# A change to a kernel

A Trainium2 kernel in Tile for eight cores. Each change is traced through the code before it is run; then its result is given, and at the end why.

## The inputs

From the reference program:

~~~python
kernel_name = 'mk_conv_attn_hybrid_d2_conv_nhwc768_r4_fec9df'
~~~

The reference program's inputs, by name, type and shape, before any split over the cores:

~~~text
x: bfloat16 [4, 16, 16, 192]
L0_conv_gate_w: bfloat16 [8, 192]
L0_conv_fc1_w: bfloat16 [8, 512, 192]
L0_conv_fc1_b: bfloat16 [8, 512]
L0_conv_fc2_w: bfloat16 [8, 192, 512]
L0_conv_fc2_b: bfloat16 [8, 192]
L0_conv_w1_w: bfloat16 [512, 192]
L0_conv_w1_b: bfloat16 [512]
L0_conv_w3_w: bfloat16 [512, 192]
L0_conv_w3_b: bfloat16 [512]
L0_conv_w2_w: bfloat16 [192, 512]
L0_conv_w2_b: bfloat16 [192]
L1_attn_w_qkv: bfloat16 [576, 192]
L1_attn_w_out: bfloat16 [192, 192]
L1_attn_b_out: bfloat16 [192]
L1_ffn_w_gate: bfloat16 [192, 16]
L1_ffn_expert_bias: bfloat16 [16]
L1_ffn_wg: bfloat16 [16, 192, 384]
L1_ffn_wu: bfloat16 [16, 192, 384]
L1_ffn_wd: bfloat16 [16, 384, 192]
L1_ffn_swg: bfloat16 [192, 384]
L1_ffn_swu: bfloat16 [192, 384]
L1_ffn_swd: bfloat16 [384, 192]
~~~

## The kernel

This version passes the check below.

~~~python
import numpy as np
import ml_dtypes
from concourse import mybir
import concourse.bass as bass
from concourse.libnrt import PhysicalAddress
from concourse.masks import make_identity
from concourse.replica_groups import get_dma_mask_from_physical, logical_to_physical_core_id
F32 = mybir.dt.float32
BF = mybir.dt.bfloat16
HF = mybir.dt.float16
ACT = mybir.ActivationFunctionType
ALU = mybir.AluOpType
AX = mybir.AxisListType
PE_POOL = mybir.EngineType.Pool
GROUPS = [list(range(8))]
LN2_A, LN2_B = 1.1142578125, 0.6220703125
def input_shard_spec():
    b = ("core_a", "core_b")
    return {
        "x": (b, None, None, None),
        "L0_conv_fc1_w": ("hbm", None, None),
        "L0_conv_fc1_b": ("hbm", None),
        "L0_conv_fc2_w": ("hbm", None, None),
        "L0_conv_fc2_b": ("hbm", None),
        "L0_conv_w1_w": ("hbm", None),
        "L0_conv_w1_b": ("hbm",),
        "L0_conv_w3_w": ("hbm", None),
        "L0_conv_w3_b": ("hbm",),
        "L0_conv_w2_w": (None, "hbm"),
    }
PLAN = (
    "e1 D0 m2 e2 v0 D1 m3 x0 D2 e3 T0 m4 x1 c0 f2 D3 e4 T1 P0 m5 x2 c1 f2 D4 e5 T2 P1 c2 f2 D5 x3 T3 P2 c3 f2 x4 T4 P3 c4 f2"
    " P4 n0 f3 x5 T5 c5 P5 n1"
)
def pair_matrices():
    m = np.zeros((64, 2, 128), np.float32)
    for p in range(64):
        for q in range(128):
            if p // 2 == (q % 64) // 2:
                m[p, 0, q] = 0.5
                m[p, 1, q] = 0.5 if p % 2 == 0 else -0.5
    return m
def kernel(tc, ins, outs):
    nc = tc.nc
    same = (np.arange(128)[:, None] % 32) == (np.arange(128)[None, :] % 32)
    mask_np = np.concatenate([same * 1.0, same * -LN2_B], 1).astype(np.float16)
    pm_dram = nc.inline_tensor(pair_matrices().reshape(64, 256))
    mask_dram = nc.inline_tensor(mask_np)
    with tc.sbuf_pool(name="sb", bufs=1) as sb, tc.sbuf_pool(name="rot", bufs=3) as rot:
        rcv = sb.tile([128, 2, 2, 192], F32, name="rcv")
        oall = sb.tile([128, 8, 192], BF, name="oall")
        warm = sb.tile([128, 512], BF, name="warm")
        nc.vector.memset(warm[:], 0.0)
        nc.vector.memset(oall[:], 0.0)
        with tc.collective(
            replica_groups=GROUPS, shared_outs=[rcv[:], oall[:]], sems=2
        ) as cc:
            with tc.manual_schedule():
                body(tc, nc, cc, sb, rot, ins, outs, rcv, oall, pm_dram, mask_dram, warm)
def body(tc, nc, cc, sb, rot, ins, outs, rcv, oall, pm_dram, mask_dram, warm):
    V, S, T, G = nc.vector, nc.scalar, nc.tensor, nc.gpsimd
    x16 = sb.tile([128, 2, 192], BF, name="x16")
    nc.sync.dma_start(
        out=x16[:], in_=ins["x"].rearrange("o h w c -> (o h w) c").rearrange("(p j) c -> p j c", j=2)
    )
    w13 = sb.tile([128, 2, 2, 192], BF, name="w13")
    S.dma_start(out=w13[:, 0], in_=ins["L0_conv_w1_w"].rearrange("(p i) c -> p i c", i=2))
    S.dma_start(out=w13[:, 1], in_=ins["L0_conv_w3_w"].rearrange("(p i) c -> p i c", i=2))
    pm = sb.tile([64, 2, 128], F32, name="pm")
    nc.sync.dma_start(out=pm[:], in_=pm_dram[:, :].rearrange("p (a b) -> p a b", a=2))
    w2a = sb.tile([128, 256], BF, name="w2a")
    w2b = sb.tile([64, 256], BF, name="w2b")
    S.dma_start(out=w2a[:], in_=ins["L0_conv_w2_w"][0:128, :])
    S.dma_start(out=w2b[:], in_=ins["L0_conv_w2_w"][128:192, :])
    S.preload_act_table(ACT.Gelu)
    wf1 = sb.tile([128, 4, 4, 192], BF, name="wf1")
    wf2a = sb.tile([128, 4, 512], BF, name="wf2a")
    wf2b = sb.tile([128, 2, 512], BF, name="wf2b")
    b1 = sb.tile([128, 4, 4], BF, name="b1")
    f1w, f2w = ins["L0_conv_fc1_w"], ins["L0_conv_fc2_w"]
    for pr in range(2):
        es = slice(2 * pr, 2 * pr + 2)
        for e in (2 * pr, 2 * pr + 1):
            nc.sync.dma_start(out=wf1[:, e], in_=f1w[e].rearrange("(p i) c -> p i c", i=4))
        nc.sync.dma_start(out=wf2a[:, es], in_=f2w[es, 0:128, :].rearrange("e c i -> c e i"))
        for a in range(2):
            nc.sync.dma_start(out=wf2b[64 * a : 64 * a + 64, pr], in_=f2w[2 * pr + a, 128:192, :])
    ident = sb.tile([128, 128], BF, name="ident")
    make_identity(nc, ident[:])
    mhalf = sb.tile([128, 1], F32, name="mhalf")
    G.memset(mhalf[:], -0.5)
    epst = sb.tile([128, 1], F32, name="epst")
    G.memset(epst[:], 1e-5)
    waug = sb.tile([128, 2, 5], HF, name="waug")
    G.memset(waug[:], 0.5)
    pid = G.partition_id()
    gw = sb.tile([8, 192], BF, name="gw")
    G.dma_start(out=gw[0:4], in_=ins["L0_conv_gate_w"][bass.ds((pid % 2) * 4, 4), :])
    G.dma_start(out=gw[4:8], in_=ins["L0_conv_gate_w"][bass.ds(4 - (pid % 2) * 4, 4), :])
    b13 = sb.tile([128, 2, 2], BF, name="b13")
    G.dma_start(out=b13[:, 0], in_=ins["L0_conv_w1_b"].rearrange("(p i) -> p i", i=2))
    G.dma_start(out=b13[:, 1], in_=ins["L0_conv_w3_b"].rearrange("(p i) -> p i", i=2))
    identh = sb.tile([128, 128], HF, name="identh")
    V.tensor_copy(out=identh[:], in_=ident[:])
    identl = sb.tile([128, 128], HF, name="identl")
    V.tensor_scalar(out=identl[:], in0=ident[:], scalar1=LN2_A, scalar2=None, op0=ALU.mult)
    def tr2(out, lo, hi=None, ident=ident):
        hi = lo if hi is None else hi
        p = lo.shape[0]
        T.transpose(out[0:64], lo, ident[0:p, 0:p])
        T.transpose(out[64:128], hi, ident[0:p, 0:p])
    z = sb.tile([128, 2, 192], F32, name="z")
    wqkT = sb.tile([128, 3, 2, 8, 32], BF, name="wqkT")
    vv = sb.tile([128, 2, 12, 17], HF, name="vv")
    wvT = sb.tile([128, 3, 96], BF, name="wvT")
    woT = sb.tile([96, 2, 192], BF, name="woT")
    with tc.psum_pool(name="psA", bufs=2) as pa:
        def dummies(n, ps):
            for _ in range(n):
                T.matmul(ps[:, 0:512], lhsT=warm[:, 0:128], rhs=warm[:], start=True, stop=True)
        dps = pa.tile([128, 512], F32, name="dps", tag="o")
        dummies(5, dps)
        gps = pa.tile([128, 4], F32, name="gps", tag="o")
        xTl = pa.tile([64, 3, 256], BF, name="xTl", tag="fb")
        for k in range(3):
            for j in range(2):
                T.transpose(xTl[:, k, j * 128 : j * 128 + 128], x16[:, j, k::3], ident[:])
        xTp = pa.tile([128, 3, 256], BF, name="xTp", tag="fa")
        for k in range(3):
            for j in range(2):
                tr2(xTp[:, k, j * 128 : j * 128 + 128], x16[:, j, k::3])
        st6 = sb.tile([64, 2, 6], F32, name="st6")
        mv = sb.tile([64, 2], F32, name="mv")
        xflat = xTl[:].rearrange("p k t -> p (k t)")
        for h in range(2):
            V.bn_stats(out=st6[:, h, :], in_=xflat[:, 384 * h : 384 * h + 384])
        V.bn_aggr(out=mv[:], in_=st6[:].rearrange("p a b -> p (a b)"))
        def tr_batch(items):
            ps = pa.tile([128, 8, 128], BF, name="tps", tag="tp")
            for n, a in enumerate(items):
                if isinstance(a, tuple):
                    tr2(ps[:, n, :], *a)
                else:
                    T.transpose(ps[:, n, :], a, ident[:])
            return ps
        def pk(ap, k):
            return ap.rearrange("p a c -> p (a c)")[:, k::3]
        w13T = sb.tile([128, 2, 3, 128], BF, name="w13T")
        ps = tr_batch([pk(w13[:, g], k) for g in range(2) for k in range(3)])
        S.copy(out=w13T[:].rearrange("p g k c -> p (g k) c"), in_=ps[:, 0:6, :])
        T.matmul(gps[:, 1:2], lhsT=pm[:, 0, :], rhs=epst[0:64], start=True, stop=False, skip_group_check=True)
        T.matmul(gps[:, 0:2], lhsT=pm[:, 0, :], rhs=mv[:, 0:2], start=False, stop=True, skip_group_check=True)
        T.matmul(gps[:, 2:3], lhsT=pm[:, 1, :], rhs=mv[:, 0:1], start=False, stop=True, skip_group_check=True)
        gr = sb.tile([128, 1], F32, name="gr")
        gs = sb.tile([128, 3], F32, name="gs")
        V.tensor_copy(out=gs[:], in_=gps[:, 0:3])
        V.scalar_tensor_tensor(out=gr[:], in0=gs[:, 2:3], scalar=gs[:, 2:3], in1=gs[:, 1:2], op0=ALU.mult, op1=ALU.add)
        rs = sb.tile([128, 1], F32, name="rs")
        G.tensor_tensor(out=rs[:], in0=gr[:], in1=mhalf[:], op=ALU.pow)
        G.dma_start(out=b1[:], in_=ins["L0_conv_fc1_b"].rearrange("e (p i) -> p e i", i=4))
        bb = sb.tile([5, 192], BF, name="bb")
        G.dma_start(out=bb[0:4], in_=ins["L0_conv_fc2_b"][:, :])
        G.dma_start(out=bb[4:5], in_=ins["L0_conv_w2_b"][:].unsqueeze(0))
        maskt = sb.tile([128, 256], HF, name="maskt")
        G.dma_start(out=maskt[:], in_=mask_dram[:, :])
        bo = sb.tile([128, 192], BF, name="bo")
        G.dma_start(out=bo[:], in_=ins["L1_attn_b_out"][:].partition_broadcast(128))
        wgt = sb.tile([64, 3, 16], BF, name="wgt")
        G.dma_start(out=wgt[:], in_=ins["L1_ffn_w_gate"].rearrange("(p k) e -> p k e", k=3))
        eb = sb.tile([128, 16], BF, name="eb")
        G.dma_start(out=eb[:], in_=ins["L1_ffn_expert_bias"][:].partition_broadcast(128))
        G.memset(wqkT[:], 0.0)
        G.memset(vv[:, :, :, 16:17], 1.0)
        f1T = sb.tile([128, 4, 6, 128], BF, name="f1T")
        f2T = sb.tile([128, 4, 4, 192], BF, name="f2T")
        def ev(eng, out, in_):
            if eng is S:
                S.copy(out=out, in_=in_)
            else:
                V.tensor_copy(out=out, in_=in_)
        def prep1(x, e):
            ps = tr_batch([pk(wf1[:, x, 2 * i : 2 * i + 2], k) for i in range(2) for k in range(3)])
            ev(e, f1T[:, x], ps[:, 0:6])
        def prep3(pr, e):
            es = slice(2 * pr, 2 * pr + 2)
            ps = tr_batch([wf2b[:, pr, ic::4] for ic in range(4)])
            ev(e, f2T[:, es, :, 128:192], ps[:, 0:4, :].rearrange("p i (e c) -> p e i c", e=2))
        def prep4(pr, e):
            es = slice(2 * pr, 2 * pr + 2)
            ps = tr_batch([wf2a[:, e_, ic::4] for e_ in (2 * pr, 2 * pr + 1) for ic in range(4)])
            ev(e, f2T[:, es, :, 0:128], ps[:].rearrange("p (e i) c -> p e i c", e=2))
        prep1(0, S)
        w2T = sb.tile([128, 2, 192], BF, name="w2T")
        gwT = sb.tile([64, 3, 8], BF, name="gwT")
        ps = pa.tile([128, 512], BF, name="tps2", tag="o")
        for ic in range(2):
            T.transpose(ps[:, 192 * ic : 192 * ic + 128], w2a[:, ic::2], ident[:])
            T.transpose(ps[:, 192 * ic + 128 : 192 * ic + 192], w2b[:, ic::2], ident[0:64, 0:64])
        prep1(1, S)
        for k in range(3):
            T.transpose(ps[0:64, 384 + 8 * k : 392 + 8 * k], gw[:, k::3], ident[0:8, 0:8])
        dps = pa.tile([128, 512], F32, name="dps2", tag="fb")
        dummies(5, dps)
        xnT = sb.tile([128, 3, 256], HF, name="xnT")
        for k in range(3):
            V.tensor_scalar(
                out=xnT[:, k, :], in0=xTp[:, k, :], scalar1=gs[:, 0:1], scalar2=rs[:],
                op0=ALU.subtract, op1=ALU.mult,
            )
        V.tensor_copy(out=gwT[:].rearrange("p a c -> p (a c)"), in_=ps[0:64, 384:408])
        V.tensor_copy(out=w2T[:].rearrange("p a c -> p (a c)"), in_=ps[:, 0:384])
        hs = sb.tile([128, 2, 256], HF, name="hs")
        pgu = [pa.tile([128, 2, 256], F32, name=f"pgu{a}", tag="f" + "ab"[a]) for a in range(2)]
        for g in range(2):
            for k in range(3):
                for a in range(2):
                    T.matmul(pgu[a][:, g], lhsT=w13T[64 * a : 64 * a + 64, g, k], rhs=xnT[64 * a : 64 * a + 64, k],
                             start=(k == 0), stop=(k == 2))
        lgp = pa.tile([128, 2, 8], F32, name="lgp", tag="o")
        for j in range(2):
            for k in range(3):
                T.matmul(
                    lgp[:, j, :], lhsT=xnT[0:64, k, j * 128 : j * 128 + 128], rhs=gwT[:, k, :],
                    start=(k == 0), stop=(k == 2),
                )
        gg = sb.tile([128, 2, 256], HF, name="gg")
        for ic in range(2):
            S.activation(out=gg[:, ic], in_=pgu[ic][:, 0], func=ACT.Gelu, bias=b13[:, 0, ic : ic + 1])
        hh = [sb.tile([128, 4, 256], HF, name=f"hh{e}") for e in range(4)]
        def fc1(e):
            pp = [pa.tile([128, 2, 256], F32, name=f"pf{a}", tag="f" + "ab"[a]) for a in range(2)]
            for i in range(2):
                for k in range(3):
                    for a in range(2):
                        T.matmul(
                            pp[a][:, i], lhsT=f1T[64 * a : 64 * a + 64, e, i * 3 + k],
                            rhs=xnT[64 * a : 64 * a + 64, k], start=(k == 0), stop=(k == 2),
                        )
            return pp
        def gelu(e, pp):
            for i in range(2):
                for a in range(2):
                    ic = 2 * i + a
                    S.activation(out=hh[e][:, ic], in_=pp[a][:, i], func=ACT.Gelu, bias=b1[:, e, ic : ic + 1])
        w8 = sb.tile([128, 2, 8], F32, name="w8")
        pos = {}
        def fc2(e, acc=True):
            po = pos[e] = pa.tile([128, 2, 192], F32, name="po", tag="o")
            for j in range(2):
                for ic in range(4):
                    T.matmul(po[:, j], lhsT=hh[e][:, ic, j * 128 : j * 128 + 128], rhs=f2T[:, e, ic],
                             start=(ic == 0), stop=(ic == 3))
            if acc:
                fc2_acc(e)
        def fc2_acc(e):
            po = pos.pop(e)
            for j in range(2):
                V.scalar_tensor_tensor(
                    out=z[:, j], in0=po[:, j], scalar=w8[:, j, e : e + 1], in1=z[:, j],
                    op0=ALU.mult, op1=ALU.add,
                )
        lg = sb.tile([128, 2, 8], F32, name="lg")
        V.tensor_copy(out=lg[:], in_=lgp[:])
        pp0 = fc1(0)
        m8 = sb.tile([128, 2, 8], F32, name="m8")
        nm = sb.tile([128, 2], F32, name="nm")
        th = sb.tile([128, 2, 8], F32, name="th")
        ge = sb.tile([128, 2, 8], F32, name="ge")
        for j in range(2):
            V.max(out=m8[:, j, :], in_=lg[:, j, :])
        for j in range(2):
            V.tensor_scalar(out=nm[:, j : j + 1], in0=m8[:, j, 0:1], scalar1=m8[:, j, 1:2], scalar2=-0.5,
                            op0=ALU.add, op1=ALU.mult)
        for j in range(2):
            V.tensor_scalar(out=ge[:, j], in0=lg[:, j], scalar1=m8[:, j, 1:2], scalar2=0.5,
                            op0=ALU.is_ge, op1=ALU.mult)
        for ic in range(2):
            V.scalar_tensor_tensor(
                out=hs[:, ic], in0=pgu[ic][:, 1], scalar=b13[:, 1, ic : ic + 1], in1=gg[:, ic],
                op0=ALU.add, op1=ALU.mult,
            )
        gelu(0, pp0)
        for j in range(2):
            S.activation(out=th[:, j, :], in_=lg[:, j, :], func=ACT.Tanh, bias=nm[:, j : j + 1], scale=1.0)
        prep3(0, V)
        prep4(0, V)
        pp1 = fc1(1)
        gelu(1, pp1)
        for j in range(2):
            V.scalar_tensor_tensor(out=w8[:, j], in0=th[:, j], scalar=1.0, in1=ge[:, j], op0=ALU.add, op1=ALU.mult)
        V.tensor_copy(out=waug[:, :, 0:4], in_=w8[:, :, 0:4])
        prep1(2, V)
        po = pa.tile([128, 2, 192], F32, name="po", tag="o")
        for j in range(2):
            for ic in range(2):
                T.matmul(po[:, j], lhsT=hs[:, ic, j * 128 : j * 128 + 128], rhs=w2T[:, ic],
                         start=(ic == 0 and j == 0), stop=False, skip_group_check=True)
        prep1(3, V)
        pp2 = fc1(2)
        gelu(2, pp2)
        wTp = pa.tile([5, 2, 128], HF, name="wTp", tag="tp")
        for j in range(2):
            T.transpose(wTp[:, j, :], waug[:, j, :], identh[:])
        wT = sb.tile([5, 2, 128], HF, name="wT")
        V.tensor_copy(out=wT[:], in_=wTp[:])
        fc2(0, False)
        for j in range(2):
            T.matmul(po[:, j], lhsT=wT[:, j, :], rhs=bb[:], start=False, stop=True, skip_group_check=True)
        V.scalar_tensor_tensor(out=z[:], in0=x16[:], scalar=0.5, in1=po[:], op0=ALU.mult, op1=ALU.add)
        fc2_acc(0)
        pp3 = fc1(3)
        gelu(3, pp3)
        prep3(1, V)
        prep4(1, V)
        fc2(1)
        fc2(2)
        fc2(3)
        wqk_n = sb.tile([96, 2, 2, 192], BF, name="wqk_n")
        wv_n = sb.tile([96, 2, 192], BF, name="wv_n")
        wo_n = sb.tile([96, 2, 192], BF, name="wo_n")
        wqkv = ins["L1_attn_w_qkv"]
        nc.sync.dma_start(out=wqk_n[:], in_=wqkv[0:384, :].rearrange("(m b r) c -> r m b c", m=2, b=2))
        nc.sync.dma_start(out=wv_n[:], in_=wqkv[384:576, :].rearrange("(b r) c -> r b c", b=2))
        nc.sync.dma_start(out=wo_n[:], in_=ins["L1_attn_w_out"].rearrange("(b r) c -> r b c", b=2))
        NE = 17
        wgu = sb.tile([128, NE, 3, 384], BF, name="wgu")
        wd = sb.tile([128, NE, 3, 192], BF, name="wd")
        nc.sync.dma_start(out=wgu[0:64, 16], in_=ins["L1_ffn_swg"].rearrange("(p k) i -> p k i", k=3))
        nc.sync.dma_start(out=wgu[64:128, 16], in_=ins["L1_ffn_swu"].rearrange("(p k) i -> p k i", k=3))
        nc.sync.dma_start(out=wd[:, 16], in_=ins["L1_ffn_swd"].rearrange("(p k) c -> p k c", k=3))
        for e in range(0, 16, 4):
            if e == 4:
                late = []
            for o in range(2):
                es = slice(e + o, e + o + 3, 2)
                h0, h1 = slice(0, 64), slice(64, 128)
                hg, hu = (h0, h1) if o == 0 else (h1, h0)
                d = nc.sync.dma_start(out=wgu[hg, es], in_=ins["L1_ffn_wg"][es].rearrange("e (p k) i -> p e k i", k=3))
                if e == 4 and o == 0:
                    late.append(d)
                nc.sync.dma_start(out=wgu[hu, es], in_=ins["L1_ffn_wu"][es].rearrange("e (p k) i -> p e k i", k=3))
            es = slice(e, e + 4)
            nc.sync.dma_start(out=wd[:, es], in_=ins["L1_ffn_wd"][es].rearrange("e (p k) c -> p e k c", k=3))
        id96 = ident[0:96, 0:96]
        ps = pa.tile([128, 6, 96], BF, name="tpq", tag="tp")
        for m in range(2):
            for k in range(3):
                T.transpose(ps[:, m * 3 + k, :], pk(wqk_n[:, m], k), id96)
        for m in range(2):
            S.activation(
                out=wqkT[:, :, m, 0:6, 0:16],
                in_=ps[:, 3 * m : 3 * m + 3, :].rearrange("p k (h d) -> p k h d", h=6),
                func=ACT.Copy, scale=(0.25, 1.0)[m],
            )
        ps = pa.tile([128, 3, 96], BF, name="tpv", tag="tp")
        for k in range(3):
            T.transpose(ps[:, k], pk(wv_n[:], k), id96)
        S.copy(out=wvT[:], in_=ps[:])
        ps = pa.tile([96, 2, 192], BF, name="tpo", tag="tp")
        for b in range(2):
            for c in range(2):
                T.transpose(ps[:, c, b * 96 : b * 96 + 96], wo_n[:, b, c * 96 : c * 96 + 96], id96)
        S.copy(out=woT[:], in_=ps[:])
        S.preload_act_table_set("natural_log_exp_and_others")
        dps = pa.tile([128, 512], F32, name="dps", tag="o")
        dummies(10, dps)
    for arm in tc.SwitchCoreId([PE_POOL], n=128):
        j = arm.logical % 2
        me, peer = arm.pa.pnc, arm.pa.pnc ^ 1
        tr = []
        for n, (dst, core) in enumerate([(1, peer), (1, peer), (0, me), (0, me)]):
            slot = n % 2
            dj = j if core == me else 1 - j
            tile_ = dj if slot == 0 else 1 - dj
            tr.append(
                bass.RemoteDMATransfer(
                    dma_engine_mask=0xF << (4 * n),
                    srcs=[z[:, tile_, :]],
                    dsts=[bass.Dst(rcv[:, dst, slot, :], rid=arm.pa.rid, pnc=core, write_sem=cc.sems[0].sem)],
                    alu_op=bass.HOSTGEN_ALU_COPY,
                )
            )
        cc.remote_dma_fused(tr)
    cc.wait_inc(cc.sems[0], 16, acquire=[rcv[:]])
    with tc.psum_pool(name="psB", bufs=1) as pb:
        SC = {}
        zz = [pb.tile([128, 512], F32, name=f"z{a}") for a in range(2)]
        z0, z1 = zz[0][:], zz[1][:]
        t = [sb.tile([128, 192], F32, name=f"t{s}") for s in range(2)]
        xn = [sb.tile([128, 192], HF, name=f"xn{s}") for s in range(2)]
        st2 = sb.tile([128, 2, 6], F32, name="st2")
        mv2 = sb.tile([128, 2, 2], F32, name="mv2")
        lnv = sb.tile([128, 2], F32, name="lnv")
        rs2 = sb.tile([128, 2], F32, name="rs2")
        t0 = V.tensor_tensor(out=t[0][:], in0=rcv[:, 0, 0], in1=rcv[:, 1, 0], op=ALU.add)
        tc.add_manual_dep(
            late[0].ins, t0.ins.name,
            mybir.DependencyInfo(mybir.DependencyClass.Sync, mybir.DependencyReason.DATA),
            reason="bulk weight loads follow the pair exchange",
        )
        G.tensor_tensor(out=t[1][:], in0=rcv[:, 0, 1], in1=rcv[:, 1, 1], op=ALU.add)
        for s in range(2):
            V.bn_stats(out=st2[:, s, :], in_=t[s][:])
            V.bn_aggr(out=mv2[:, s, :], in_=st2[:, s, :])
            S.activation(out=lnv[:, s : s + 1], in_=mv2[:, s, 1:2], func=ACT.Ln, bias=epst[:])
            S.activation(out=rs2[:, s : s + 1], in_=lnv[:, s : s + 1], func=ACT.Exp, scale=-0.5)
        xaT = sb.tile([128, 3, 256], HF, name="xaT")
        for s in range(2):
            xap = zz[s][:].bitcast(HF)[:, 0:384].rearrange("p (k c) -> p k c", k=3)
            V.tensor_scalar(out=xn[s][:], in0=t[s][:], scalar1=mv2[:, s, 0:1], scalar2=rs2[:, s : s + 1],
                            op0=ALU.subtract, op1=ALU.mult)
            for k in range(3):
                tr2(xap[:, k], xn[s][:, k::3], ident=identh)
        for s in range(2):
            xap = zz[s][:].bitcast(HF)[:, 0:384].rearrange("p (k c) -> p k c", k=3)
            ev((V, S)[s], xaT[:, :, 128 * s : 128 * s + 128], xap)
        tb = sb.tile([128, 192], F32, name="tb")
        G.tensor_tensor(out=tb[:], in0=t[0][:], in1=bo[:], op=ALU.add)
        q0T = [sb.tile([128, 128], HF, name=f"q0T{a}") for a in range(2)]
        k0T = [sb.tile([128, 256], HF, name=f"k0T{a}") for a in range(2)]
        qk1T = [sb.tile([128, 384], HF, name=f"qk1T{a}") for a in range(2)]
        kps = [pb.tile([128, 256], F32, name=f"kp{a}", tag=f"S{2 + a}") for a in range(2)]
        qk1p = [pb.tile([128, 384], F32, name=f"qkp{a}", tag=f"S{4 + a}") for a in range(2)]
        def qk(m, w, dst):
            for k in range(3):
                for a in range(2):
                    rows = slice(64 * a, 64 * a + 64)
                    T.matmul(dst[a], lhsT=wqkT[rows, k, m, 4 * w : 4 * w + 4].rearrange("p h d -> p (h d)"),
                             rhs=xaT[rows, k, 0 : (256 if m else 128)], start=(k == 0), stop=(k == 2))
        def scores(g):
            SC[g] = pb.tile([128, 2, 256], F32, name=f"S{g}", tag=f"S{g}")
            i = g % 4
            rows = slice(32 * i, 32 * i + 16)
            for u in range(2):
                q_, k_ = (q0T[u][rows], k0T[u][rows]) if g < 4 else (qk1T[u][rows, 0:128], qk1T[u][rows, 128:384])
                T.matmul(SC[g][:, u], lhsT=q_, rhs=k_, start=(u == 0), stop=False, skip_group_check=True)
            T.matmul(SC[g][:, :, 0:128], lhsT=identl[:], rhs=maskt[:, 128:256].unsqueeze(1).to_broadcast([128, 2, 128]),
                     start=False, stop=True, skip_group_check=True)
        def fill(n, tag):
            fp = pb.tile([128, 512], F32, name="fill", tag=tag)
            for _ in range(n):
                T.matmul(fp[:], lhsT=warm[:, 0:128], rhs=warm[:], start=True, stop=True)
        vps = [z0[:, 0:192], z1[:, 0:192]]
        ops = z1[:, 256:460].rearrange("p (h d) -> p h d", h=12)
        head_of = [0, 6, 1, 7, 2, 8, 3, 9, 4, 10, 5, 11]
        nm1 = sb.tile([128, 12], F32, name="nm1")
        sm1 = sb.tile([128, 12], F32, name="sm1")
        sm = sb.tile([128, 12], F32, name="sm")
        r1 = sb.tile([128, 12], F32, name="r1")
        nr1 = sb.tile([128, 12], F32, name="nr1")
        E = [sb.tile([128, 2, 256], HF, name=f"E{g}") for g in range(6)]
        U = [sb.tile([128, 2, 256], HF, name=f"U{g}") for g in range(6)]
        P = [sb.tile([128, 2, 256], HF, name=f"P{g}") for g in range(6)]
        PT = [sb.tile([128, 4, 128], HF, name=f"PT{g}") for g in range(6)]
        pool_scaled = [True, True, True, True, True, False]
        def st_max(g):
            V.tensor_reduce(out=nm1[:, 2 * g : 2 * g + 2], in_=SC[g][:], axis=AX.X, op=ALU.max, negate=True)
        def st_exp(g):
            for i in range(2):
                h = 2 * g + i
                S.activation(out=E[g][:, i], in_=SC[g][:, i], func=ACT.Exp,
                             bias=nm1[:, h : h + 1], accum_out=sm1[:, h : h + 1])
        def st_sum(g):
            hs_ = slice(2 * g, 2 * g + 2)
            for i in range(2):
                h = 2 * g + i
                mx = rot.tile([128, 128], HF, name="mx")
                V.tensor_tensor_reduce(out=mx[:], in0=E[g][:, i, 0:128], in1=maskt[:, 0:128], scale=1.0,
                                       scalar=sm1[:, h : h + 1], op0=ALU.mult, op1=ALU.add,
                                       accum_out=sm[:, h : h + 1])
            V.reciprocal(out=r1[:, hs_], in_=sm[:, hs_])
            if pool_scaled[g]:
                for i in range(2):
                    h = 2 * g + i
                    G.tensor_scalar(out=U[g][:, i], in0=E[g][:, i], scalar1=r1[:, h : h + 1],
                                    scalar2=r1[:, h : h + 1], op0=ALU.mult, op1=ALU.subtract)
            else:
                V.tensor_scalar(out=nr1[:, hs_], in0=r1[:, hs_], scalar1=-1.0, scalar2=None, op0=ALU.mult)
        def st_exp2(g):
            if pool_scaled[g]:
                S.activation(out=P[g][:], in_=U[g][:], func=ACT.Exp)
            else:
                for i in range(2):
                    h = 2 * g + i
                    S.activation(out=P[g][:, i], in_=E[g][:, i], func=ACT.Exp, bias=nr1[:, h : h + 1],
                                 scale=r1[:, h : h + 1])
        def st_pv(g):
            bank = (z0, ptb[:])[g % 2]
            ptp = bank.bitcast(HF)[:, 0:512].rearrange("p (n c) -> p n c", n=4)
            for i in range(2):
                for s in range(2):
                    T.transpose(ptp[:, 2 * i + s], P[g][:, i, s * 128 : s * 128 + 128], identh[:])
            return ptp
        def st_ev(g):
            V.tensor_copy(out=PT[g][:], in_=ptps[g])
        def st_pv2(g):
            for i in range(2):
                h = head_of[2 * g + i]
                for s in range(2):
                    T.matmul(ops[:, h], lhsT=PT[g][:, 2 * i + s], rhs=vv[:, s, h],
                             start=(s == 0), stop=(s == 1))
        qk(0, 0, [z0[:, 0:128], z1[:, 0:128]])
        qk(0, 1, [p[:, 0:128] for p in qk1p])
        for a in range(2):
            V.tensor_copy(out=q0T[a][:], in_=zz[a][:, 0:128])
        qk(1, 0, [p[:] for p in kps])
        S.copy(out=k0T[0][:], in_=kps[0][:])
        V.tensor_copy(out=k0T[1][:], in_=kps[1][:])
        qk(1, 1, [p[:, 128:384] for p in qk1p])
        for a in range(2):
            S.copy(out=qk1T[a][:], in_=qk1p[a][:])
        fill(2, "S1")
        for g in range(4):
            scores(g)
        st_max(0)
        st_exp(0)
        st_max(1)
        for s in range(2):
            for k in range(3):
                for a in range(2):
                    T.matmul(vps[a][:, s * 96 : s * 96 + 96], lhsT=xaT[64 * a : 64 * a + 64, k, s * 128 : s * 128 + 128],
                             rhs=wvT[64 * a : 64 * a + 64, k], start=(k == 0), stop=(k == 2))
        scores(4)
        scores(5)
        ptb = pb.tile([128, 512], F32, name="ptb", tag="S0")
        ptps = {}
        def vv_evac(_):
            for a in range(2):
                V.tensor_copy(out=vv[:, :, 6 * a : 6 * a + 6, 0:16],
                              in_=vps[a].rearrange("p (s h d) -> p s h d", s=2, h=6))
        def st_tr(g):
            ptps[g] = st_pv(g)
        r2 = sb.tile([128, 12], F32, name="r2")
        ao = sb.tile([128, 192], HF, name="ao")
        ops2, r22 = ops.rearrange("p (a h) d -> p a h d", a=2), r2[:].rearrange("p (a h) -> p a h", a=2)
        ao2 = ao[:].rearrange("p (a h d) -> p a h d", a=2, h=6)
        def normalize(part):
            hs_ = (slice(0, 5), slice(5, 6))[part]
            V.reciprocal(out=r22[:, :, hs_], in_=ops2[:, :, hs_, 16])
            V.tensor_tensor(out=ao2[:, :, hs_], in0=ops2[:, :, hs_, 0:16],
                            in1=r22[:, :, hs_].unsqueeze(3).to_broadcast([128, 2, 5 - 4 * part, 16]), op=ALU.mult)
        steps = dict(f=lambda n: fill(n, "S1"), n=normalize, e=st_exp, D=st_sum, m=st_max, v=vv_evac, x=st_exp2, T=st_tr, c=st_ev, P=st_pv2)
        for w in PLAN.split():
            steps[w[0]](int(w[1:]))
        aop = zz[0][0:96].bitcast(HF)[:, 0:256].rearrange("p (c n) -> p c n", c=2)
        for c in range(2):
            T.transpose(aop[:, c], ao[:, c * 96 : c * 96 + 96], identh[:])
        aoT = sb.tile([96, 2, 128], HF, name="aoT")
        V.tensor_copy(out=aoT[:], in_=aop)
        wps = z1[:, 0:192]
        for c in range(2):
            T.matmul(wps, lhsT=aoT[:, c], rhs=woT[:, c], start=(c == 0), stop=(c == 1))
        wps2 = pb.tile([128, 512], F32, name="wps2", tag="S0")
        for _ in range(4):
            T.matmul(wps2[:], lhsT=warm[:, 0:128], rhs=warm[:], start=True, stop=True)
        t2 = sb.tile([128, 192], F32, name="t2")
        V.tensor_tensor(out=t2[:], in0=wps, in1=tb[:], op=ALU.add)
        xn3 = sb.tile([128, 192], HF, name="xn3")
        st3 = sb.tile([128, 6], F32, name="st3")
        mv3 = sb.tile([128, 3], F32, name="mv3")
        V.bn_stats(out=st3[:], in_=t2[:])
        V.bn_aggr(out=mv3[:, 0:2], in_=st3[:])
        rs3 = sb.tile([128, 1], F32, name="rs3")
        S.activation(out=mv3[:, 2:3], in_=mv3[:, 1:2], func=ACT.Ln, bias=epst[:])
        S.activation(out=rs3[:], in_=mv3[:, 2:3], func=ACT.Exp, scale=-0.5)
        S.preload_act_table(ACT.Silu)
        V.tensor_scalar(out=xn3[:], in0=t2[:], scalar1=mv3[:, 0:1], scalar2=rs3[:],
                        op0=ALU.subtract, op1=ALU.mult)
        xfp = z0.bitcast(HF)[:, 512:896].rearrange("p (k c) -> p k c", k=3)
        xfT = sb.tile([128, 3, 128], HF, name="xfT")
        for k in range(3):
            tr2(xfp[:, k], xn3[:, k::3], ident=identh)
        V.tensor_copy(out=xfT[:], in_=xfp)
        accA, accB = z0[:, 0:192], z1[:, 0:192]
        t2h = sb.tile([128, 192], BF, name="t2h")
        t2l = sb.tile([128, 192], BF, name="t2l")
        G.tensor_copy(out=t2h[:], in_=t2[:])
        G.tensor_tensor(out=t2l[:], in0=t2[:], in1=t2h[:], op=ALU.subtract)
        bc = sb.tile([128, 8, 128], HF, name="bc")
        xs = sb.tile([128, 8, 3, 128], HF, name="xs")
        order = [16] + list(range(16))
        def gu_mm(n, cs, slot):
            e = order[n]
            hg, hu = (slice(64, 128), slice(0, 64)) if e % 2 else (slice(0, 64), slice(64, 128))
            gp = pb.tile([128, 3, 128], F32, name="gp", tag=f"S{slot % 3}")
            up = pb.tile([128, 3, 128], F32, name="up", tag=f"S{3 + slot % 3}")
            for c in cs:
                for k in range(3):
                    T.matmul(gp[:, c], lhsT=wgu[hg, e, k, c::3], rhs=xfT[hg, k], start=(k == 0), stop=(k == 2))
                    T.matmul(up[:, c], lhsT=wgu[hu, e, k, c::3],
                             rhs=xfT[hu, k] if n < 3 else xs[hu, e // 2, k], start=(k == 0), stop=(k == 2))
            return gp, up
        def act(gp, cs):
            sg = rot.tile([128, 3, 128], BF, name="sg")
            S.activation(out=sg[:, cs], in_=gp[:, cs], func=ACT.Silu)
            return sg
        def mul(up, sg, cs):
            hf = rot.tile([128, 3, 128], BF, name="hf")
            V.tensor_tensor(out=hf[:, cs], in0=up[:, cs], in1=sg[:, cs], op=ALU.mult)
            return hf
        def down(n, hf, cs):
            e = order[n]
            for c in cs:
                for a, acc in ((0, accA), (1, accB)):
                    T.matmul(acc, lhsT=hf[64 * a : 64 * a + 64, c], rhs=wd[64 * a : 64 * a + 64, e, c],
                             start=(n == 0 and c == 0 and a == 1), stop=(n == 16 and c == 2), skip_group_check=True)
        C3, ALL = range(3), slice(0, 3)
        g0_, u0_ = gu_mm(0, C3, 0)
        fgp = z1[:, 256:272]
        for k in range(3):
            T.matmul(fgp, lhsT=xfT[0:64, k], rhs=wgt[:, k], start=(k == 0), stop=(k == 2))
        f8 = sb.tile([128, 8], F32, name="f8")
        fn = sb.tile([128, 1], F32, name="fn")
        ft = sb.tile([128, 16], F32, name="ft")
        fg = sb.tile([128, 16], F32, name="fg")
        cb = sb.tile([128, 16], HF, name="cb")
        fl = sb.tile([128, 16], F32, name="fl")
        V.tensor_tensor(out=fl[:], in0=fgp, in1=eb[:], op=ALU.add)
        V.max(out=f8[:], in_=fl[:])
        V.tensor_scalar(out=fn[:], in0=f8[:, 0:1], scalar1=f8[:, 1:2], scalar2=-0.5, op0=ALU.add, op1=ALU.mult)
        V.tensor_scalar(out=fg[:], in0=fl[:], scalar1=f8[:, 1:2], scalar2=0.5, op0=ALU.is_ge, op1=ALU.mult)
        g1_, u1_ = gu_mm(1, C3, 1)
        s0_ = act(g0_, ALL)
        S.activation(out=ft[:], in_=fl[:], func=ACT.Tanh, bias=fn[:], scale=1.0)
        V.scalar_tensor_tensor(out=cb[:], in0=ft[:], scalar=1.0, in1=fg[:], op0=ALU.add, op1=ALU.mult)
        h0_ = mul(u0_, s0_, ALL)
        def bcast(q, slot):
            bp = pb.tile([128, 4, 128], F32, name="bp", tag=f"S{slot}")
            m = 4 - q
            for n in range(m):
                e = 2 * (1 + 4 * q + n)
                T.matmul(bp[0:64, n], lhsT=cb[:, e + 1 : e + 2].to_broadcast([128, 64]), rhs=identh[:],
                         start=True, stop=True)
                T.matmul(bp[64:128, n], lhsT=cb[:, e : e + 1].to_broadcast([128, 64]), rhs=identh[:],
                         start=True, stop=True)
            S.copy(out=bc[:, 1 + 4 * q : 1 + 4 * q + m], in_=bp[:, 0:m])
        def scale_x(n):
            V.tensor_tensor(out=xs[:, n], in0=xfT[:], in1=bc[:, n : n + 1, :].to_broadcast([128, 3, 128]),
                            op=ALU.mult)
        bcast(0, 0)
        s1_ = act(g1_, ALL)
        scale_x(1)
        bp01 = z1[:, 0:256].rearrange("p (e c) -> p e c", e=2)
        for e in range(2):
            T.matmul(bp01[:, e], lhsT=cb[:, e : e + 1].to_broadcast([128, 128]), rhs=identh[:], start=True, stop=True)
        bc01 = sb.tile([128, 2, 128], HF, name="bc01")
        V.tensor_copy(out=bc01[:], in_=bp01)
        g2_, u2_ = gu_mm(2, C3, 2)
        bcast(1, 3)
        s2_ = act(g2_, ALL)
        def post(hf, e):
            h2 = rot.tile([128, 3, 128], BF, name="h2", bufs=2)
            V.tensor_tensor(out=h2[:], in0=hf[:], in1=bc01[:, e : e + 1].to_broadcast([128, 3, 128]), op=ALU.mult)
            return h2
        h1_ = mul(u1_, s1_, ALL)
        h1_ = post(h1_, 0)
        for a in range(2):
            T.matmul(accA, lhsT=ident[:], rhs=(t2h, t2l)[a][:], start=(a == 0), stop=False, skip_group_check=True)
        hfs = {0: h0_, 1: h1_}
        for n in range(3, 17):
            last = n == 16
            cs, sl = (range(2), slice(0, 2)) if last else (C3, ALL)
            gp, up = gu_mm(n, cs, n)
            if n == 3:
                h2_ = mul(u2_, s2_, ALL)
                hfs[2] = post(h2_, 1)
                scale_x(2)
            down(n - 3, hfs.pop(n - 3), C3) if n == 3 else None
            sg = act(gp, sl)
            hfs[n] = mul(up, sg, sl)
            if n % 2 == 1 and n < 13:
                scale_x((n + 3) // 2)
            if last:
                gp, up = gu_mm(n, range(2, 3), n + 1)
                sg = act(gp, slice(2, 3))
                hl_ = mul(up, sg, slice(2, 3))
            down(n - 2, hfs.pop(n - 2), C3)
        down(15, hfs.pop(15), C3)
        down(16, hfs.pop(16), range(2))
        down(16, hl_, range(2, 3))
        oa = sb.tile([128, 192], F32, name="oa")
        o = sb.tile([128, 192], BF, name="o")
        S.copy(out=oa[:], in_=accA)
        V.tensor_tensor(out=o[:], in0=accB, in1=oa[:], op=ALU.add)
    for arm in tc.SwitchCoreId([PE_POOL], n=256):
        lg_, r = arm.logical, arm.logical % 8
        tgt = logical_to_physical_core_id(lg_ - r, arm.node_id_4, trn_type="TRN2")
        m = get_dma_mask_from_physical(int(arm) % 128, tgt)
        m = sum(1 << i for i in [i for i in range(16) if m >> i & 1][:8])
        pa_ = PhysicalAddress.from_phys(tgt, node_id=arm.node_id_4)
        cc.remote_dma(oall[:, r, :], o[:], remote_sem=cc.sems[1], pid=pa_.pnc, routing_id=pa_.rid, dma_engine_mask=m)
        if r == 0:
            cc.wait_inc(cc.sems[1], 64, acquire=[oall[:]])
    nc.sync.dma_start(
        out=outs[0].rearrange("b h w c -> (b h w) c").rearrange("(b p j) c -> p b j c", b=4, j=2),
        in_=oall[:].rearrange("p (b j) c -> p b j c", b=4),
    )
~~~

## The check

Each version is built for the chip and then run in the instruction-level simulator with its race detector on. The run must end, and the outputs must be finite and agree with the reference within bounds. A version can fail by a data race, a semaphore race, a deadlock, NaN or inf, wrong values, a read of memory that it has not written, or a refusal by the build. The simulator fills memory that was never written with NaN and refuses most reads of bytes that still belong to an earlier tile. Tile gives a tile its slot at its first write; tiles of one tag take their slots in the order in which the code first writes them, while other ready work may be reordered; a deadlock over slots is found when the kernel is built. The race detector takes semaphore waits and drains, with what follows from them, as order. Queue order serves between TensorE's matmuls and transposes, except in the row-tile case below; on another engine it does not order a compute instruction's write after an earlier compute instruction's read, whatever the distance. It also counts as data races, when nothing orders them, two engines on one PSUM bank and 32-partition quadrant, reads included; two matmuls from different row tiles of one tiling mode into one bank and quadrant; and two Pool instructions in which different Q7 cores both read or both write the same 16 partitions, the cores being counted from each operand's start partition. A wait on an engine's compute instruction covers its earlier compute instructions. Most reads of SBUF or PSUM bytes last written under another tensor's name are refused, padding included.

## Change 1, to the kernel above

~~~diff
--- before.py
+++ after.py
@@ -29,8 +29,8 @@
         "L0_conv_w2_w": (None, "hbm"),
     }
 PLAN = (
-    "e1 D0 m2 e2 v0 D1 m3 x0 D2 e3 T0 m4 x1 c0 f2 D3 e4 T1 P0 m5 x2 c1 f2 D4 e5 T2 P1 c2 f2 D5 x3 T3 P2 c3 f2 x4 T4 P3 c4 f2"
-    " P4 n0 f3 x5 T5 c5 P5 n1"
+    "e1 D0 m2 e2 v0 D1 m3 x0 D2 e3 T0 m4 x1 c0 D3 e4 T1 f2 P0 m5 x2 c1 D4 e5 T2 f2 P1 c2 D5 x3 T3 f2 P2 c3 x4 T4 f2 P3 c4"
+    " n0 x5 T5 P4 c5 P5 n1"
 )
 def pair_matrices():
     m = np.zeros((64, 2, 128), np.float32)
@@ -363,7 +363,7 @@
         S.copy(out=woT[:], in_=ps[:])
         S.preload_act_table_set("natural_log_exp_and_others")
         dps = pa.tile([128, 512], F32, name="dps", tag="o")
-        dummies(10, dps)
+        dummies(8, dps)
     for arm in tc.SwitchCoreId([PE_POOL], n=128):
         j = arm.logical % 2
         me, peer = arm.pa.pnc, arm.pa.pnc ^ 1
@@ -404,6 +404,12 @@
             V.bn_aggr(out=mv2[:, s, :], in_=st2[:, s, :])
             S.activation(out=lnv[:, s : s + 1], in_=mv2[:, s, 1:2], func=ACT.Ln, bias=epst[:])
             S.activation(out=rs2[:, s : s + 1], in_=lnv[:, s : s + 1], func=ACT.Exp, scale=-0.5)
+        def log_mask(g):
+            SC[g] = pb.tile([128, 2, 256], F32, name=f"S{g}", tag=f"S{g}")
+            T.matmul(SC[g][:, :, 0:128], lhsT=identl[:], rhs=maskt[:, 128:256].unsqueeze(1).to_broadcast([128, 2, 128]),
+                     start=True, stop=False, skip_group_check=True)
+        for g in range(4):
+            log_mask(g)
         xaT = sb.tile([128, 3, 256], HF, name="xaT")
         for s in range(2):
             xap = zz[s][:].bitcast(HF)[:, 0:384].rearrange("p (k c) -> p k c", k=3)
@@ -419,8 +425,8 @@
         q0T = [sb.tile([128, 128], HF, name=f"q0T{a}") for a in range(2)]
         k0T = [sb.tile([128, 256], HF, name=f"k0T{a}") for a in range(2)]
         qk1T = [sb.tile([128, 384], HF, name=f"qk1T{a}") for a in range(2)]
-        kps = [pb.tile([128, 256], F32, name=f"kp{a}", tag=f"S{2 + a}") for a in range(2)]
-        qk1p = [pb.tile([128, 384], F32, name=f"qkp{a}", tag=f"S{4 + a}") for a in range(2)]
+        kps = [pb.tile([128, 256], F32, name=f"kp{a}", tag=f"S{4 + a}") for a in range(2)]
+        qk1p = [z[:, 128:512] for z in (z0, z1)]
         def qk(m, w, dst):
             for k in range(3):
                 for a in range(2):
@@ -428,14 +434,11 @@
                     T.matmul(dst[a], lhsT=wqkT[rows, k, m, 4 * w : 4 * w + 4].rearrange("p h d -> p (h d)"),
                              rhs=xaT[rows, k, 0 : (256 if m else 128)], start=(k == 0), stop=(k == 2))
         def scores(g):
-            SC[g] = pb.tile([128, 2, 256], F32, name=f"S{g}", tag=f"S{g}")
             i = g % 4
             rows = slice(32 * i, 32 * i + 16)
             for u in range(2):
                 q_, k_ = (q0T[u][rows], k0T[u][rows]) if g < 4 else (qk1T[u][rows, 0:128], qk1T[u][rows, 128:384])
-                T.matmul(SC[g][:, u], lhsT=q_, rhs=k_, start=(u == 0), stop=False, skip_group_check=True)
-            T.matmul(SC[g][:, :, 0:128], lhsT=identl[:], rhs=maskt[:, 128:256].unsqueeze(1).to_broadcast([128, 2, 128]),
-                     start=False, stop=True, skip_group_check=True)
+                T.matmul(SC[g][:, u], lhsT=q_, rhs=k_, start=False, stop=True, skip_group_check=True)
         def fill(n, tag):
             fp = pb.tile([128, 512], F32, name="fill", tag=tag)
             for _ in range(n):
@@ -446,8 +449,7 @@
         nm1 = sb.tile([128, 12], F32, name="nm1")
         sm1 = sb.tile([128, 12], F32, name="sm1")
         sm = sb.tile([128, 12], F32, name="sm")
-        r1 = sb.tile([128, 12], F32, name="r1")
-        nr1 = sb.tile([128, 12], F32, name="nr1")
+        rr = sb.tile([128, 6, 2, 2], F32, name="rr")
         E = [sb.tile([128, 2, 256], HF, name=f"E{g}") for g in range(6)]
         U = [sb.tile([128, 2, 256], HF, name=f"U{g}") for g in range(6)]
         P = [sb.tile([128, 2, 256], HF, name=f"P{g}") for g in range(6)]
@@ -468,22 +470,19 @@
                 V.tensor_tensor_reduce(out=mx[:], in0=E[g][:, i, 0:128], in1=maskt[:, 0:128], scale=1.0,
                                        scalar=sm1[:, h : h + 1], op0=ALU.mult, op1=ALU.add,
                                        accum_out=sm[:, h : h + 1])
-            V.reciprocal(out=r1[:, hs_], in_=sm[:, hs_])
+            V.reciprocal(out=rr[:, g, 0], in_=sm[:, hs_])
+            V.tensor_scalar(out=rr[:, g, 1], in0=rr[:, g, 0], scalar1=-1.0, scalar2=None, op0=ALU.mult)
             if pool_scaled[g]:
                 for i in range(2):
-                    h = 2 * g + i
-                    G.tensor_scalar(out=U[g][:, i], in0=E[g][:, i], scalar1=r1[:, h : h + 1],
-                                    scalar2=r1[:, h : h + 1], op0=ALU.mult, op1=ALU.subtract)
-            else:
-                V.tensor_scalar(out=nr1[:, hs_], in0=r1[:, hs_], scalar1=-1.0, scalar2=None, op0=ALU.mult)
+                    G.tensor_scalar(out=U[g][:, i], in0=E[g][:, i], scalar1=rr[:, g, 0, i : i + 1],
+                                    scalar2=rr[:, g, 1, i : i + 1], op0=ALU.mult, op1=ALU.add)
         def st_exp2(g):
             if pool_scaled[g]:
                 S.activation(out=P[g][:], in_=U[g][:], func=ACT.Exp)
             else:
                 for i in range(2):
-                    h = 2 * g + i
-                    S.activation(out=P[g][:, i], in_=E[g][:, i], func=ACT.Exp, bias=nr1[:, h : h + 1],
-                                 scale=r1[:, h : h + 1])
+                    S.activation(out=P[g][:, i], in_=E[g][:, i], func=ACT.Exp, bias=rr[:, g, 1, i : i + 1],
+                                 scale=rr[:, g, 0, i : i + 1])
         def st_pv(g):
             bank = (z0, ptb[:])[g % 2]
             ptp = bank.bitcast(HF)[:, 0:512].rearrange("p (n c) -> p n c", n=4)
@@ -500,28 +499,29 @@
                     T.matmul(ops[:, h], lhsT=PT[g][:, 2 * i + s], rhs=vv[:, s, h],
                              start=(s == 0), stop=(s == 1))
         qk(0, 0, [z0[:, 0:128], z1[:, 0:128]])
-        qk(0, 1, [p[:, 0:128] for p in qk1p])
+        qk(1, 0, [p[:] for p in kps])
         for a in range(2):
             V.tensor_copy(out=q0T[a][:], in_=zz[a][:, 0:128])
-        qk(1, 0, [p[:] for p in kps])
         S.copy(out=k0T[0][:], in_=kps[0][:])
         V.tensor_copy(out=k0T[1][:], in_=kps[1][:])
+        qk(0, 1, [p[:, 0:128] for p in qk1p])
         qk(1, 1, [p[:, 128:384] for p in qk1p])
         for a in range(2):
-            S.copy(out=qk1T[a][:], in_=qk1p[a][:])
-        fill(2, "S1")
+            S.copy(out=qk1T[a][:], in_=qk1p[a])
         for g in range(4):
             scores(g)
         st_max(0)
         st_exp(0)
         st_max(1)
+        for g in (4, 5):
+            log_mask(g)
+        for g in (4, 5):
+            scores(g)
         for s in range(2):
             for k in range(3):
                 for a in range(2):
                     T.matmul(vps[a][:, s * 96 : s * 96 + 96], lhsT=xaT[64 * a : 64 * a + 64, k, s * 128 : s * 128 + 128],
                              rhs=wvT[64 * a : 64 * a + 64, k], start=(k == 0), stop=(k == 2))
-        scores(4)
-        scores(5)
         ptb = pb.tile([128, 512], F32, name="ptb", tag="S0")
         ptps = {}
         def vv_evac(_):
~~~

### Trace

1. Hunks in diff order.
 - `PLAN` is rewritten: the `f` fills move, and `P4` and `n0` change places.
 - `dummies(10, dps)` becomes 8 in psA tag `o`.
 - `log_mask(g)` is new. It allocates `SC[g]` (tag `S{g}`, one 2 KiB bank) and writes columns 0:128 of both halves with `start=True`; it is called for g 0..3 before the transposes.
 - `kps` moves from tags S2/S3 to S4/S5; `qk1p` becomes `z0[:,128:512]` and `z1[:,128:512]`.
 - `scores` loses its allocation and mask matmul, and both its matmuls become `start=False`.
 - `r1` and `nr1` become `rr` [128,6,2,2]; the Pool op becomes mult/add.
 - The qk order changes, `fill(2,"S1")` goes, and `log_mask`/`scores` for 4 and 5 now precede the `vps` matmuls.

2. Banks. psB holds z0, z1 and tags S0..S5, which is eight banks of 2 KiB. With bufs=1, S0..S3 first go to `SC[0..3]`, and S4/S5 go to `kps` and then to `SC[4]`/`SC[5]`. The `kps` readers (`S.copy(out=k0T[0][:]...)` and the V copy) are issued before `log_mask(4)`, so those slots come free. S1 is next wanted by the first `f2`, after `e1`, the last reader of `SC[1]`. S0 is next wanted by `ptb`, first written at `T1`, after `st_exp(0)`. No slot cycle appears.

3. Does seeding with the mask keep the sums right? `log_mask` with `start=True` clears the bank's bits and sets those of columns 0:128 and 256:384. `scores(g)` u=0 with `start=False` then adds at 0:128 and overwrites at 128:256; u=1 does the same at 256:384 and 384:512. The Trainium skill's PSUM page says a matmul without first_mm adds where the bit is set and overwrites where it is clear. The passing `gps[:, 0:2]` matmul already mixes one set and one clear column. `maskt` and `identl` are written earlier under their own names. All 512 columns are written before `st_max`, so the value is mask plus score, as before.

4. Row tiles. `log_mask` uses all 128 rows; `scores(g)` uses one 32-row tile per bank (rows 32*(g%4)). Two different row tiles of one mode never meet in one bank there. In `qk`, a=0 writes z0 or `kps[0]` and a=1 writes z1 or `kps[1]`, so the two 64-row tiles keep separate banks.

5. z0/z1 now hold q0 in 0:128, then q1 in 128:256 and k1 in 256:512. Could `qk(0,1)` collide with the V copy of `zz[a][:, 0:128]`? They are accesses to the same tile and bank, and Tile serialises same-bank pairs of two engines. The later `start=True` clears only bits, so q1 data survives `qk(1,1)`. `S.copy(out=qk1T[a][:], in_=qk1p[a])` reads 384 columns, all written. `vps` then overwrites z columns 0:192 after those copies, again through tracked dependencies on the same tile.

6. `rr`. The reciprocal writes `rr[:, g, 0]` ([128,2]) and the negation writes `rr[:, g, 1]`; Pool reads both as fp32 [P,1] scalars. E*r + (-r) equals the old E*r - r. For g=5 the ACT path reads the same two. Both are written in `st_sum(g)`, and every `D` precedes its `x`. This is sound and legal in SBUF.

7. PLAN dependencies. Each g needs D, x, T, c, P in that order.
 - First trip: D0, x0, T0, c0, P0 hold, and `v0` precedes T0, which reuses z0.
 - Middle: T2 (z0) comes after c0 and c1; T3 (ptb) comes after c1. Sound.
 - Last: c4, x5, T5, P4, c5, P5 hold; T5 writes ptb after c3.

 That leaves the two `normalize` calls.

8. What does `n0` read? `hs_ = slice(0, 5)` over `ops2` "p (a h) d" with six h per a: heads 0..4 and 6..10. `head_of` gives g=4 the heads 4 and 10, written only by `P4`. The old plan had `P4 n0`. The new tail is "P3 c4 n0 x5 T5 P4 c5 P5 n1", so `n0` reads heads 4 and 10 before `P4` writes them. Program order defines the dependency Tile records: n0's read comes first and P4's write waits for it, so this is an ordered stale read, not a race.

9. Does anything redo those heads? `n1` takes `slice(5, 6)`, heads 5 and 11 only. `ao2` for heads 4 and 10 keeps what `n0` produced.

10. What bytes lie there? `ops = z1[:, 256:460]`, 17 columns per head: head 4 is columns 324:341, head 10 is 426:443. In the old kernel no psB writer reaches those columns before P4. Now `qk1p[1]` is `z1[:,128:512]`, and `qk(1, 1, ...)` writes z1[:,256:512] with k1. The columns are therefore written, and under the same tile name, so neither an unwritten read nor a foreign-tile read arises. P0..P3 write only other heads' columns, and their `start=True` clears bits, not data.

11. What are the stale values? The k1 output partition is h*32+d for head slots 4..7. `G.memset(wqkT[:], 0.0)` followed by the fill of `[:, :, m, 0:6, 0:16]` leaves d 16..31 zero and slots 6 and 7 entirely zero. So z1 partitions 16..31, 48..63 and 64..127 hold exact 0 in columns 256:512.

12. `V.reciprocal(out=r22[:, :, hs_], in_=ops2[:, :, hs_, 16])` reads column 340 (head 4) and 442 (head 10). On those partitions the input is 0, so the result is inf. The following `tensor_tensor` multiplies stale 0 by inf: NaN in `ao`. The transpose, the `woT` matmul and `t2` carry it to the output.

13. Remaining places: fewer dummies and fills only feed unread banks. Nothing there is met earlier.

14. Ranking: steps 8 to 12 hold on every schedule. Without the z1 reuse the early `n0` would meet PSUM bytes not written under `z1`'s name; with it, the bytes are written, and zeros on the partitions of step 11. The forecast is therefore inf from the reciprocal, then NaN, ahead of any comparison of values.

Verdict before the run: it produces NaN or inf (chance of passing: 3 in 100).

### Result

The version produced NaN or inf.

~~~text
concourse.bass_interp.WorkerFailure: Worker process crashed during simulation: 1 (exit code 1), 2 (exit code 1), 3 (exit code 1), 4 (exit code 1), 5 (exit code 1), 6 (exit code 1), 7 (exit code 1), 8 (exit code 1)
Worker 1 raised bass_rust.NonfiniteError: r2_840 has 3072 nonfinite elements, 15%
(The other workers' errors are in this exception's `raised`, and on stderr.)
~~~

## Trying a fix

Steps 8 to 12 found this fault. `r2_840` is `r2`, read in `n0` as a [128, 2, 5, 16] broadcast of 20480 elements. Zero denominators of heads 4 and 10 on 96 partitions give 96 * 2 * 16 = 3072, which is 15%. `n0` must follow `P4`.

~~~diff
--- before.py
+++ after.py
@@ -31,5 +31,5 @@
 PLAN = (
     "e1 D0 m2 e2 v0 D1 m3 x0 D2 e3 T0 m4 x1 c0 D3 e4 T1 f2 P0 m5 x2 c1 D4 e5 T2 f2 P1 c2 D5 x3 T3 f2 P2 c3 x4 T4 f2 P3 c4"
-    " n0 x5 T5 P4 c5 P5 n1"
+    " x5 T5 P4 n0 c5 P5 n1"
 )
 def pair_matrices():
~~~

With `P4` ahead of `n0`, all ten denominators that `n0` reads are softmax sums, and heads 5 and 11 stay with `n1`. `T5` stays ahead of `P4`, as the change wanted; it writes `ptb` after `c3`, and `P5` follows `n0`'s read of `z1` by a tracked dependency. No tile or slot is added. The mask seeding and `z1` reuse ran before the stop, but a race report or the value comparison could still have been hidden. Chance of passing: 90 in 100.

The patched version passed the check.

The run confirms that `n0` behind `P4` clears the check; the patched version was not run on a chip. The patch cures the fault and adds no wait beyond the one on `P4`. It gives up an overlap: `T5` stays ahead of `P4` in TensorE's queue and needs `x5`, so `n0` can no longer run beside `x5`. The pass covers the mask seeding, the `z1` reuse and `rr` together, with none tested alone. The code shows no other place to mend.

## Why change 1 failed

The deciding rule comes from the code: a read takes what earlier program order wrote, and the tracked dependency keeps that order without asking whether the producer has run. Before the change `P4 n0` stood side by side in `PLAN`, so heads 4 and 10 were always computed before they were normalized.

On a chip the harm would be real (not run): `n1` redoes only heads 5 and 11, so `ao` would keep values built from k1 for heads 4 and 10.

The trace in hindsight. The forecast was right. Steps 8 to 10 decided it: `n0` ahead of `P4`, nothing redoing heads 4 and 10, and the columns already written under the same tile name, which ruled out an unwritten read. The 96 partitions of step 11 hold. The named tensor bears out step 12's reciprocal; its later spread through `ao` to the output was not run, since the simulator stopped at `r2`. The patched version keeps the mask seeding, the z1 reuse and `rr`, so the doubts of steps 3, 5 and 6 are settled for the check.

To carry over. When a schedule string is reordered, list for each consuming step every slice it reads and find the step that writes each one first; where a buffer has been reused, also work out which stale values an early read would meet.
